# A change to a kernel

A Trainium2 kernel in Tile. Each change is traced through the code before it is run; then its result is given, and at the end why.

## The inputs

From the reference program:

~~~python
kernel_name = 'mk_gnn_preln_d4_gnn_r16_f88f90'
~~~

The reference program's inputs, by name, type and shape:

~~~text
x: float32 [6250, 128]
src: int32 [206250]
dst: int32 [206250]
edge_weight: float32 [206250]
L0_gnn_W1: float32 [128, 128]
L0_gnn_b1: float32 [128]
L0_gnn_W2: float32 [128, 128]
L0_gnn_b2: float32 [128]
L1_gnn_Wl: float32 [128, 128]
L1_gnn_bl: float32 [128]
L1_gnn_Wr: float32 [128, 128]
L1_gnn_gn_weight: float32 [128]
L1_gnn_gn_bias: float32 [128]
L1_gnn_mean_scale: float32 [128]
L2_gnn_x_clique: float32 [3125, 128]
L2_gnn_W: float32 [128, 128]
L2_gnn_b: float32 [128]
L3_gnn_W_in: float32 [128, 128]
L3_gnn_b_in: float32 [128]
L3_gnn_W_msg: float32 [128, 128]
L3_gnn_W_ih: float32 [384, 128]
L3_gnn_b_ih: float32 [384]
L3_gnn_W_hh: float32 [384, 128]
L3_gnn_b_hh: float32 [384]
L3_gnn_W_out: float32 [128, 128]
L3_gnn_b_out: float32 [128]
~~~

## The kernel

This version passes the check below. Parts that the changes do not touch are left out, as marked.

~~~python
from contextlib import ExitStack
from itertools import chain
import concourse.bass as bass
import concourse.tile as tile
from concourse import mybir
from concourse._compat import with_exitstack
from concourse.masks import make_identity
F32 = mybir.dt.float32
I32 = mybir.dt.int32
BF16 = mybir.dt.bfloat16
AF = mybir.ActivationFunctionType
ALU = mybir.AluOpType
DVE = mybir.EngineType.DVE
P = 128
D = 128
N = 6250
NB = -(-N // P)
NR = N - (NB - 1) * P
NPAD = NB * P
# ... lines 20 to 22 left out
NC = EC + 1
NQ = 3125
# ... lines 25 to 28 left out
GB = 4
GROUPS = [(g, min(GB, NB - g)) for g in range(0, NB, GB)]
EPS = 1e-5
@with_exitstack
def general(ctx: ExitStack, tc: tile.TileContext, a: dict, out: bass.AP):
    nc = tc.nc
    const = ctx.enter_context(tc.tile_pool(name="const", bufs=1))
    state = ctx.enter_context(tc.tile_pool(name="state", bufs=1))
    small = ctx.enter_context(tc.tile_pool(name="small", bufs=3))
    dram = ctx.enter_context(tc.tile_pool(name="dram", bufs=1, space=bass.MemoryType.DRAM))
    psum = ctx.enter_context(tc.tile_pool(name="psum", bufs=2, space=bass.MemoryType.PSUM))
# ... lines 40 to 47 left out
    before = const.tile([P, P], F32, name="before")
    nc.vector.tensor_scalar(before, iota_f, iota_p, None, op0=ALU.is_gt)
# ... lines 50 to 59 left out
    with tc.tile_pool(name="sort", bufs=1) as sort, tc.tile_pool(name="scan", bufs=2) as scan:
# ... lines 61 to 78 left out
        def place(key, pay, row, blocks):
# ... lines 80 to 86 left out
            for b in range(NB):
                m = scan.tile([P, NC], F32, name="mask")
                nc.vector.tensor_scalar(m, hi, float(b), None, op0=ALU.is_equal, op1=ALU.add,
                                        accum_out=count[:, b : b + 1])
            p_off = psum.tile([P, NB], F32, name="pA")
            nc.tensor.matmul(p_off, before, count, start=True, stop=True)
            first = small.tile([P, NB], F32, name="first")
# ... lines 94 to 102 left out
            p_base = psum.tile([P, NB], F32, name="pA")
# ... lines 104 to 112 left out
            iota_t = scan.tile([NB, NSTP], F32, name="run")
# ... lines 114 to 119 left out
                p_blk = psum.tile([1, 512], F32, name="pA")
# ... lines 121 to 124 left out
            slot = scan.tile([P, NC], F32, name="slot", bufs=1)
            nc.vector.memset(slot, 0.0)
            for b in range(NB):
                m = scan.tile([P, NC], F32, name="mask")
                nc.vector.tensor_scalar(m, hi, float(b), None, op0=ALU.is_equal)
                run = scan.tile([P, NC], F32, name="run")
# ... lines 131 to 139 left out
        def scatter(table, blank_dma, row, pay, edges, key):
            sync = mybir.DependencyInfo(mybir.DependencyClass.Sync, mybir.DependencyReason.DATA)
            dmas = []
            for c in range(NC):
# ... lines 144 to 149 left out
                tc.add_manual_dep(s.ins, blank_dma.ins.name, sync, reason="over the blank table")
                dmas.append(s)
            back = nc.sync.dma_start(edges, table.rearrange("(p t) k -> p t k", p=P))
            for s in dmas:
                tc.add_manual_dep(back.ins, s.ins.name, sync, reason="every row")
# ... lines 155 to 160 left out
    def weights(name, k=D, n=D):
        t = const.tile([k, n], F32, name=name)
        nc.scalar.dma_start(t, a[name])
        return t
    w1, w2, wl, wr, wc = (weights(n) for n in ("W1T", "W2T", "WlT", "WrT", "WcT"))
    w_in, w_msg, w_out = (weights(n) for n in ("W_inT", "W_msg", "W_outT"))
    w_ih, w_hh = weights("W_ihT", D, 3 * D), weights("W_hhT", D, 3 * D)
    b12, bl, b_out = weights("b12", 2), weights("bl", 1), weights("b_out", 1)
    b_in, b_ih, b_hh = weights("b_in", D, 1), weights("b_ih", D, 3), weights("b_hh", D, 3)
    b_rz = const.tile([P, 2], F32, name="b_rz")
    nc.vector.tensor_add(b_rz, b_ih[:, :2], b_hh[:, :2])
    def row_everywhere(name):
        t = const.tile([P, D], F32, name=name)
        nc.scalar.dma_start(t, a[name].to_broadcast([P, D]))
        return t
    mean_scale, gn_weight = row_everywhere("mean_scale"), row_everywhere("gn_weight")
    gn_bias, bc = row_everywhere("gn_bias"), row_everywhere("bc")
    b_res = const.tile([P, D], F32, name="b_res")
    nc.vector.tensor_add(b_res, gn_bias, bc)
    work = ctx.enter_context(tc.tile_pool(name="work", bufs=2))
    ring = ctx.enter_context(tc.tile_pool(name="ring", bufs=6))
    late = ctx.enter_context(tc.tile_pool(name="late", bufs=1))
    agg = late.tile([P, NPAD], F32, name="agg")
# ... lines 184 to 186 left out
    deg2 = late.tile([P, NB], F32, name="deg2")
    def rows(table, g, nb):
        return table[g * P : (g + nb) * P, :].rearrange("(b p) f -> p b f", p=P)
    def bcast(t, nb):
        return t[:, None, :].to_broadcast([P, nb, D])
    def flat(t):
        return t.rearrange("p b f -> p (b f)")
    def norm(g, nb, table):
        stats = small.tile([P, GB, 6], F32, name="stats")
        mv = small.tile([P, GB, 2], F32, name="mv")
        for j in range(nb):
            nc.vector.bn_stats(stats[:, j, :], x[:, g + j, :])
            nc.vector.bn_aggr(mv[:, j, :], stats[:, j, :])
        std = small.tile([P, GB], F32, name="std")
        nc.vector.tensor_scalar(std[:, :nb], mv[:, :nb, 1], EPS, None, op0=ALU.add)
        nc.scalar.activation(std[:, :nb], std[:, :nb], AF.Sqrt)
        rstd = small.tile([P, GB], F32, name="rstd")
        nc.vector.reciprocal(rstd[:, :nb], std[:, :nb])
        shift = small.tile([P, GB], F32, name="shift")
        nc.vector.scalar_tensor_tensor(shift[:, :nb], mv[:, :nb, 0], -1.0, rstd[:, :nb],
                                       op0=ALU.mult, op1=ALU.mult)
        for j in range(nb):
            nc.scalar.activation(h[:, g + j, :], x[:, g + j, :], AF.Relu,
                                 bias=shift[:, j : j + 1], scale=rstd[:, j : j + 1])
        if table is not None:
            nc.sync.dma_start(rows(table, g, nb), h[:, g : g + nb, :])
    def gather(tag, table, edges, blocks, acc, weighted, deg):
# ... lines 214 to 216 left out
        at = []
        for s in range(NST):
            if s % 4 == 0:
                _, at = nc.values_load_multi_w_load_instructions(
# ... lines 221 to 235 left out
            p = psum.tile([P, P + 1], F32, name="pS")
# ... lines 237 to 248 left out
        p = psum.tile([P, GB * P], F32, name="pT")
# ... lines 250 to 256 left out
    for g, nb in GROUPS:
# ... lines 258 to 266 left out
    for g, nb in GROUPS:
        norm(g, nb, node0)
    gather("0", node0, edges1, blocks1, agg, True, None)
    for g, nb in GROUPS:
        cols = slice(g * P, (g + nb) * P)
        w = nb * P
        pt = transposed(g, nb)
        inter = work.tile([P, GB * P], F32, name="wa")
        nc.vector.tensor_mul(inter[:, :w], agg[:, cols], pt[:, :w])
        po = psum.tile([P, GB * P], F32, name="pA")
# ... lines 277 to 281 left out
        full = work.tile([P, GB * P], F32, name="wb")
        nc.scalar.copy(full[:, :w], po[:, :w])
        leaky = work.tile([P, GB * P], F32, name="wc")
        nc.vector.scalar_tensor_tensor(leaky[:, :w], po[:, :w], 0.2, full[:, :w],
                                       op0=ALU.mult, op1=ALU.max)
        xg = flat(x[:, g : g + nb, :])
# ... lines 288 to 294 left out
    p_sum = psum.tile([P, D], F32, name="pS")
    for g, nb in GROUPS:
        w = nb * P
        pt = transposed(g, nb)
        ht = work.tile([P, GB * P], F32, name="wa")
        nc.scalar.copy(ht[:, :w], pt[:, :w])
        pa = psum.tile([P, GB * D], F32, name="pA")
        pb = psum.tile([P, GB * D], F32, name="pB")
        mean = work.tile([P, GB * D], F32, name="wb")
# ... lines 304 to 317 left out
    center = const.tile([P, D], F32, name="center")
    nc.vector.scalar_tensor_tensor(center, p_sum, 1.0 / N, mean_scale, op0=ALU.mult, op1=ALU.mult)
    p_sq = psum.tile([P, D], F32, name="pS")
    for g, nb in GROUPS:
        w = nb * P
        nc.vector.tensor_sub(f[:, g : g + nb, :], f[:, g : g + nb, :], bcast(center, nb))
        sq = work.tile([P, GB, D], F32, name="wb")
# ... lines 325 to 329 left out
    gain = const.tile([P, D], F32, name="gain")
# ... lines 331 to 334 left out
    hh = other
    for g, nb in GROUPS:
        cols = slice(g * P, (g + nb) * P)
        w = nb * P
        pa = psum.tile([P, GB * D], F32, name="pA")
        mean = work.tile([P, GB, D], F32, name="wb")
# ... lines 341 to 345 left out
        xg, hg, fg = (t[:, g : g + nb, :] for t in (x, h, f))
        nc.vector.tensor_mul(fg, fg, bcast(gain, nb))
        nc.gpsimd.tensor_tensor(hg, hg, bcast(b_res, nb), op=ALU.add)
# ... lines 349 to 353 left out
        ht = work.tile([P, GB * P], F32, name="wa")
# ... lines 355 to 358 left out
        pm = psum.tile([P, GB * D], F32, name="pA")
        for j in range(nb):
            nc.tensor.matmul(pm[:, j * D : (j + 1) * D], hh[:, (g + j) * P : (g + j + 1) * P],
                             w_msg, start=True, stop=True)
        msg = work.tile([P, GB, D], F32, name="wc")
# ... lines 364 to 366 left out
    for g, nb in GROUPS:
        cols = slice(g * P, (g + nb) * P)
        w = nb * P
        gates = []
        for i in range(2):
            pg = psum.tile([P, GB * P], F32, name="pA")
# ... lines 373 to 375 left out
            gate = work.tile([P, GB * P], F32, name=("wa", "wb")[i])
# ... lines 377 to 381 left out
        p_hn = psum.tile([P, GB * P], F32, name="pB")
# ... lines 383 to 386 left out
        new = work.tile([P, GB * P], F32, name="wc")
        nc.scalar.activation(new[:, :w], r[:, :w], AF.Tanh, bias=b_ih[:, 2:3])
        rest = hh[:, cols]
# ... lines 390 to 392 left out
        po = psum.tile([P, GB * D], F32, name="pT")
# ... lines 394 to 397 left out
        xg = flat(x[:, g : g + nb, :])
# ... lines 399 to 405 left out
WN = 2
H = P // WN
SB = 2
SW = SB * P
STRIPS = [(k, min(SB, NB - k * SB)) for k in range(-(-NB // SB))]
NS = len(STRIPS)
TW = 16
TI = 2
PW = 4
PT = 4
CB = 4
NQB = -(-NQ // P)
CHUNKS = [(g, min(CB, n - g)) for b, n in ((0, NQB), (NQB, NB)) for g in range(b, n, CB)]
NCH = len(CHUNKS)
CHUNK_OF = {g + j: (c, j) for c, (g, nb) in enumerate(CHUNKS) for j in range(nb)}
KB = 7
KQ = 5
# ... lines 423 to 425 left out
def fast(ctx: ExitStack, tc: tile.TileContext, a: dict, out: bass.AP, flag: bass.AP):
    nc = tc.nc
    const = ctx.enter_context(tc.tile_pool(name="f_const", bufs=1))
    dram = ctx.enter_context(tc.tile_pool(name="f_dram", bufs=1, space=bass.MemoryType.DRAM))
    small = ctx.enter_context(tc.tile_pool(name="f_small", bufs=3))
# ... lines 431 to 439 left out
    def weights(pool, name, k=D, n=D):
        t = pool.tile([k, n], F32, name="f_" + name)
        nc.scalar.dma_start(t, a[name])
        return t
    w1, w2, wr = (weights(const, n) for n in ("W1T", "W2T", "WrT"))
    def row_everywhere(pool, name, of):
        t = pool.tile([P, D], F32, name="f_" + name)
        nc.scalar.dma_start(t, of.to_broadcast([P, D]))
        return t
# ... lines 449 to 451 left out
    def bcast(t, nb):
        return t[:, None, :].to_broadcast([P, nb, D])
    cnt_d = dram.tile([NCH, P, CB, NB * P], BF16, name="cnt_d")
    cntT_d = dram.tile([P, NQB, NPAD], BF16, name="cntT_d")
    u_d = dram.tile([NPAD, D], F32, name="u_d")
    f_d = dram.tile([NPAD, D], F32, name="f_d")
    h_d = dram.tile([NPAD, D], F32, name="h_d")
    x_d = dram.tile([NPAD, D], F32, name="x_d")
    smp_d = dram.tile([NSMP, 1], I32, name="smp_d")
    deg_d = dram.tile([NS, P, WN], F32, name="deg_d")
    def rows(table, g, nb):
        return table[g * P : (g + nb) * P, :].rearrange("(b p) f -> p b f", p=P)
# ... lines 464 to 473 left out
    def norm(xs, hs, nb):
        stats = small.tile([P, CB, 6], F32, name="f_stats")
        mv = small.tile([P, CB, 2], F32, name="f_mv")
        for j in range(nb):
            nc.vector.bn_stats(stats[:, j, :], xs[:, j, :])
            nc.vector.bn_aggr(mv[:, j, :], stats[:, j, :])
        std = small.tile([P, CB], F32, name="f_std")
        nc.vector.tensor_scalar(std[:, :nb], mv[:, :nb, 1], EPS, None, op0=ALU.add)
        yield
        nc.scalar.activation(std[:, :nb], std[:, :nb], AF.Sqrt)
        yield
        rstd = small.tile([P, CB], F32, name="f_rstd")
        nc.vector.reciprocal(rstd[:, :nb], std[:, :nb])
        shift = small.tile([P, CB], F32, name="f_shift")
        nc.vector.scalar_tensor_tensor(shift[:, :nb], mv[:, :nb, 0], -1.0, rstd[:, :nb],
                                       op0=ALU.mult, op1=ALU.mult)
        yield
        for j in range(nb):
            nc.scalar.activation(hs[:, j, :], xs[:, j, :], AF.Relu,
                                 bias=shift[:, j : j + 1], scale=rstd[:, j : j + 1])
    def split(eng, parts, src, rest):
        eng.tensor_copy(parts[0], src)
        eng.tensor_tensor(rest, src, parts[0], op=ALU.subtract)
        eng.tensor_copy(parts[1], rest)
        eng.tensor_tensor(parts[2], rest, parts[1], op=ALU.subtract)
    def halves(eng, parts, src):
        eng.tensor_copy(parts[0], src)
        eng.tensor_tensor(parts[1], src, parts[0], op=ALU.subtract)
    with ExitStack() as bx:
        def pool(name, bufs):
            return bx.enter_context(tc.tile_pool(name="b_" + name, bufs=bufs))
        keep = pool("keep", 1)
        psum = bx.enter_context(tc.tile_pool(name="b_psum", bufs=1, space=bass.MemoryType.PSUM))
        smp = keep.tile([P, NSMP], mybir.dt.int16, name="smp")
        with tc.tile_pool(name="b_first", bufs=1) as first:
# ... lines 509 to 527 left out
        pay, hot, work = pool("pay", 2), pool("hot", 2), pool("work", 1)
        edge = pool("edge", 2)
        cnts, turned, once = pool("cnts", 2), pool("turned", 3), pool("once", 1)
# ... lines 531 to 534 left out
        def prepare(k):
# ... lines 536 to 539 left out
            at = small.tile([P, 1], F32, name="at")
# ... lines 541 to 544 left out
            line = once.tile([P, P], I32, name="line")
# ... lines 546 to 557 left out
            same = once.tile([P, P], BF16, name="same")
# ... lines 559 to 561 left out
            for h, half in halves_of:
# ... lines 563 to 566 left out
                node = small.tile([P, 1], F32, name="node")
# ... lines 568 to 571 left out
                yield
                here = deg[:, k, h : h + 1]
                nc.vector.tensor_scalar(same[:, half], dst[:, half], node, None, op0=ALU.is_equal,
                                        op1=ALU.add, accum_out=here)
# ... lines 576 to 579 left out
            yield
            nc.vector.tensor_scalar(same[:, half], dst[:, half], node, None, op0=ALU.is_equal,
                                    op1=ALU.add, accum_out=deg[:, k, WN - 1 : WN])
            for (h, half), node in zip(halves_of, nodes):
                nc.vector.tensor_scalar(other[:, half], dst[:, half], node, float(2 * P),
                                        op0=ALU.not_equal, op1=ALU.mult)
            sb = once.tile([P, P], I32, name="sb")
            nc.vector.tensor_scalar(sb, src, 7, None, op0=ALU.arith_shift_right)
            nc.vector.tensor_tensor(vals[:, 1, :], other, sb, op=ALU.add)
            sl = once.tile([P, P], I32, name="sl")
            nc.vector.tensor_scalar(sl, src, P - 1, None, op0=ALU.bitwise_and)
            nc.vector.tensor_copy(vals[:, 0, :], sl)
            rest = once.tile([P, P], F32, name="rest")
            split(nc.gpsimd, [vals[:, i, :] for i in (2, 3, 4)], wgt, rest)
            yield
# ... lines 595 to 598 left out
            parts = pay.tile([P, P // TI, 3, TI], BF16, name="by_edge")
            for t, i in ((keys, 0), (parts, 2)):
                to = pv[:, i : i + t.shape[2], :].rearrange("p i (q t) -> p q i t", t=TI)
                nc.scalar.copy(t, to)
            by_edge = keys, parts
            yield by_edge
        tq = TW // TI
        def one_hots(by_edge, t0):
            of = slice(t0 // TI, t0 // TI + tq)
            keys, parts = (t[:, of, :, None, :] for t in by_edge)
            def at(i, n):
                return keys[:, :, i].to_broadcast([P, tq, n, TI])
            def count_up(n):
                return iota[:, None, :n, :].to_broadcast([P, tq, n, TI])
# ... lines 613 to 616 left out
            nc.vector.tensor_tensor(k_hot[:, :, 1:], k_hot[:, :, :1].to_broadcast([P, tq, 3, NB, TI]),
                                    parts.to_broadcast([P, tq, 3, NB, TI]), op=ALU.mult)
            return s_hot, k_hot
        def count(w0, hots, cnt, edge_w):
            s_hot, k_hot = hots
            pk = psum.tile([P, WN, 512], F32, name="pK", bufs=3)
            for i in range(PW):
                (u, t), o = divmod(w0 % TW + i, TI), 2 * NB * i
                for j in (0, 2, 3):
                    for h in range(WN):
                        r = slice(h * H, (h + 1) * H)
                        if j:
                            to, rhs = slice(o + NB, o + 2 * NB), k_hot[r, u, j, :, t]
                        else:
                            to, rhs = slice(o, o + 2 * NB), k_hot[r, u, :2, :, t]
# ... lines 632 to 635 left out
            for i, m in enumerate((cnt[:, :, n0 % P : n0 % P + nn], edge_w[:, :, n0 : n0 + nn])):
                nc.scalar.copy(m.rearrange("p b (i h) -> p b i h", h=WN), by_block[:, i])
        def turn():
            kept = None
            for g in range(NQB):
                c, i = CHUNK_OF[g]
                for q in range(0, NB, 7):
                    tt = turned.tile([P, 7, P], BF16, name="tt")
                    nc.sync.dma_start_transpose(tt, cnt_d[c, :, i, q * P : (q + 7) * P])
                    if kept:
                        nc.sync.dma_start(*kept)
                    kept = cntT_d[:, g, q * P : (q + 7) * P], flat(tt)
                    yield
            nc.sync.dma_start(*kept)
        pieces = -(-SW // (WN * PW * PT))
        def layer0(k, nb, edge_w):
            g, w = k * SB, nb * P
            pl = psum.tile([P, SW], F32, name="pL")
            for i in range(pieces):
# ... lines 655 to 657 left out
                if i + 1 == pieces:
                    agg = work.tile([P, SW], F32, name="agg")
                    nc.scalar.copy(agg[:, :w], pl[:, :w])
                    ends.append(finish0(g, nb, agg))
                yield
        def finish0(g, nb, agg):
# ... lines 664 to 667 left out
            inter = work.tile([P, SW], F32, name="inter")
            nc.vector.tensor_mul(inter[:, :w], agg[:, :w], pt[:, :w])
            xs = work.tile([P, SB, D], F32, name="xs0")
            load_x(xs, g, nb)
            yield
            po = psum.tile([P, SW], F32, name="pD")
            for j in range(nb):
                s = slice(j * P, (j + 1) * P)
                nc.tensor.matmul(po[:, s], agg[:, s], w1, start=True, stop=False)
                nc.tensor.matmul(po[:, s], inter[:, s], w2, start=False, stop=True)
            full = work.tile([P, SW], F32, name="full")
            nc.vector.tensor_add(full[:, :w].rearrange("p (b f) -> p b f", f=D),
                                 po[:, :w].rearrange("p (b f) -> p b f", f=D), bcast(b12, nb))
            nc.vector.scalar_tensor_tensor(full[:, :w], full[:, :w], 0.2, full[:, :w],
                                           op0=ALU.mult, op1=ALU.max)
            nc.vector.tensor_add(flat(xs[:, :nb, :]), flat(xs[:, :nb, :]), full[:, :w])
            h1 = work.tile([P, SB, D], F32, name="h1")
            yield from norm(xs, h1, nb)
            nc.gpsimd.tensor_tensor(xs[:, :nb, :], xs[:, :nb, :], h1[:, :nb, :], op=ALU.add)
            nc.sync.dma_start(rows(u_d, g, nb), xs[:, :nb, :])
            nc.sync.dma_start(rows(h_d, g, nb), h1[:, :nb, :])
            yield
# ... lines 690 to 692 left out
            ht = work.tile([P, SW], F32, name="ht0")
            nc.scalar.copy(ht[:, :w], pt[:, :w])
            yield
            pf = psum.tile([P, SW], F32, name="pD")
            for j in range(nb):
                s = slice(j * P, (j + 1) * P)
                nc.tensor.matmul(pf[:, s], ht[:, s], wr, start=True, stop=True)
            fs = work.tile([P, SB, D], F32, name="fs")
            nc.vector.tensor_add(fs[:, :nb, :], pf[:, :w].rearrange("p (b f) -> p b f", f=D),
                                 bcast(bl, nb))
            nc.sync.dma_start(rows(f_d, g, nb), fs[:, :nb, :])
        for by_edge in prepare(0):
            pass
        before, ends, hots, turns = norms(), [], one_hots(by_edge, 0), turn()
        edges = prepare(1)
        next(edges)
        def strip(k, nb):
            nonlocal before, edges, by_edge, hots
            edge_w = edge.tile([P, NB, SW], F32, name="edge_w")
            end = ends.pop() if ends else iter(())
            last, piece, following = nb * P // WN, 0, None
            for w0 in range(0, last, PW):
                if w0 % TW == 0:
                    now, t1 = hots, w0 + TW
                    if t1 < last:
                        hots = one_hots(by_edge, t1)
                    elif following:
                        hots = one_hots(following, 0)
                if w0 * WN % P == 0:
                    cnt = cnts.tile([P, NB, P], BF16, name="cnt")
                count(w0, now, cnt, edge_w)
                g, w1 = k * SB + w0 * WN // P, w0 + PW
                if w1 * WN % P == 0:
                    c, i = CHUNK_OF[g]
                    nc.sync.dma_start(cnt_d[c, :, i, :], flat(cnt))
                if w1 % (PW * PT) and w1 < last:
                    continue
                if piece != 6:
                    next(end, None)
                if piece in (1, 3, 5):
                    next(edges, None)
                elif piece == 6:
                    following = next(edges, None)
                next(before, None)
                if piece == 7 and k + 2 < NS:
                    edges = prepare(k + 2)
                    next(edges)
                if k and piece < 8:
                    next(turns, None)
                piece += 1
            by_edge = following
            for _ in chain(before, end):
                pass
            before = layer0(k, nb, edge_w)
        strip(*STRIPS[0])
        with tc.manual_schedule():
            for k, nb in STRIPS[1:-1]:
                strip(k, nb)
        strip(*STRIPS[-1])
        end = ends.pop()
        for _ in before:
            next(end, None)
        for _ in chain(end, ends.pop(), turns):
            pass
        nc.sync.dma_start(deg_d.rearrange("s p w -> p s w"), deg)
        found = small.tile([P, 1], F32, name="found")
        nc.vector.tensor_reduce(found, deg, axis=mybir.AxisListType.XY, op=ALU.add)
        p_all = psum.tile([1, 1], F32, name="pL")
        nc.tensor.matmul(p_all, found, ones[:, :1], start=True, stop=True)
        nc.vector.tensor_copy(flag, p_all)
    late = ctx.enter_context(tc.tile_pool(name="f_late", bufs=1))
    ring = ctx.enter_context(tc.tile_pool(name="f_ring", bufs=3))
# ... lines 765 to 846 stand in the diff
            nc.gpsimd.tensor_tensor(total[:, :full, :], total[:, :full, :], blocks[:, :full, :], op=ALU.add)
        if full < nb:
            last = total[:NR, full, :]
            nc.gpsimd.tensor_tensor(last, last, blocks[:NR, full, :], op=ALU.add)
    def over_all(total):
        p = psum.tile([P, D], F32, name="pS")
# ... lines 853 to 921 stand in the diff
                                           inv2[:, g + j : g + j + 1], x[:, j, :],
                                           op0=ALU.mult, op1=ALU.add)
# ... lines 924 to 983 stand in the diff
            nc.sync.dma_start(rows(out, g, nb), x[:, :nb, :])
        else:
# ... lines 986 to 991 stand in the diff
        flag = keep.tile([1, 1], I32, name="flag")
        fast(tc, a, out, flag)
        found = nc.values_load(flag[0:1, 0:1], min_val=0, max_val=2 * E,
                               skip_runtime_bounds_check_because="a count of edges, each at most twice")
        with tc.If(found != E):
            general(tc, a, out)
def kernel(**inputs):
    import numpy as np
    import concourse.bacc as bacc
    from concourse.bass_utils import run_bass_kernel_spmd
    v = {k: np.asarray(t) for k, t in inputs.items()}
    arrays = {
        "x": v["x"],
        "src": v["src"],
        "dst": v["dst"],
        "edge_weight": v["edge_weight"],
        "W1T": v["L0_gnn_W1"].T,
        "W2T": v["L0_gnn_W2"].T,
        "b12": np.stack([v["L0_gnn_b1"], v["L0_gnn_b2"]]),
        "WlT": v["L1_gnn_Wl"].T,
        "WrT": v["L1_gnn_Wr"].T,
        "bl": v["L1_gnn_bl"][None, :],
        "gn_weight": v["L1_gnn_gn_weight"][None, :],
        "gn_bias": v["L1_gnn_gn_bias"][None, :],
        "mean_scale": v["L1_gnn_mean_scale"][None, :],
        "x_clique": v["L2_gnn_x_clique"],
        "WcT": v["L2_gnn_W"].T,
        "bc": v["L2_gnn_b"][None, :],
        "W_inT": v["L3_gnn_W_in"].T,
        "b_in": v["L3_gnn_b_in"][:, None],
        "W_msg": v["L3_gnn_W_msg"],
        "W_ihT": v["L3_gnn_W_ih"].T,
        "b_ih": v["L3_gnn_b_ih"].reshape(3, D).T,
        "W_hhT": v["L3_gnn_W_hh"].T,
        "b_hh": v["L3_gnn_b_hh"].reshape(3, D).T,
        "W_outT": v["L3_gnn_W_out"].T,
        "b_out": v["L3_gnn_b_out"][None, :],
    }
    arrays = {f"in_{k}": np.ascontiguousarray(t) for k, t in arrays.items()}
    nc = bacc.Bacc("TRN2", target_bir_lowering=False, num_devices=1)
    aps = {
        k[3:]: nc.dram_tensor(k, t.shape, mybir.dt.from_np(t.dtype), kind="ExternalInput").ap()
        for k, t in arrays.items()
    }
    out = nc.dram_tensor("out", (N, D), F32, kind="ExternalOutput").ap()
    with tile.TileContext(nc) as tc:
# ... lines 1038 to 1040 left out
~~~

## The check

Each version is built for the chip and then run in the instruction-level simulator with its race detector on. The run must end, and the outputs must be finite and agree with the reference within bounds. A version can fail by a data race, a semaphore race, a deadlock, NaN or inf, wrong values, a read of memory that it has not written, or a refusal by the build. The simulator fills memory that was never written with NaN and refuses most reads of bytes that still belong to an earlier tile. Tile gives a tile its slot at its first write; tiles of one tag take their slots in the order in which the code first writes them, while other ready work may be reordered; a deadlock over slots is found when the kernel is built. The race detector takes semaphore waits and drains, with what follows from them, as order. Queue order serves between TensorE's matmuls and transposes, except in the row-tile case below; on another engine it does not order a compute instruction's write after an earlier compute instruction's read, whatever the distance. It also counts as data races, when nothing orders them, two engines on one PSUM bank and 32-partition quadrant, reads included; two matmuls from different row tiles of one tiling mode into one bank and quadrant; and two Pool instructions in which different Q7 cores both read or both write the same 16 partitions, the cores being counted from each operand's start partition. A wait on an engine's compute instruction covers its earlier compute instructions. Most reads of SBUF or PSUM bytes last written under another tensor's name are refused, padding included.

## Change 1, to the kernel above

~~~diff
--- before.py
+++ after.py
@@ -765,82 +765,64 @@
     wide = ctx.enter_context(tc.tile_pool(name="f_wide", bufs=2))
     work = ctx.enter_context(tc.tile_pool(name="f_work", bufs=2))
     psum = ctx.enter_context(tc.tile_pool(name="f_psum", bufs=1, space=bass.MemoryType.PSUM))
-    def dense(parts, by_node, seen=None):
+    def dense(parts, by_node, seen=None, ahead=None):
         last, step, dve = (NB, KB, 4) if by_node else (NQB, KQ, 3)
-        for c, (g, nb) in enumerate(CHUNKS):
-            w = nb * P
-            acc = psum.tile([P, CB * P], F32, name="acc", bufs=2)
-            for q in range(0, last, step):
-                if by_node:
-                    t = ring.tile([P, CB, KB, P], BF16, name="ring")
-                    nc.sync.dma_start(t[:, :nb].rearrange("p b k n -> p b (k n)"),
-                                      cnt_d[c, :, :nb, q * P : (q + KB) * P])
-                    t = t[:, :nb].rearrange("p b k n -> p k b n")
+        def bring(c, g, nb, q):
+            if ahead and c == 0:
+                ahead(q + step)
+            if by_node:
+                t = ring.tile([P, CB, KB, P], BF16, name="ring")
+                nc.sync.dma_start(t[:, :nb].rearrange("p b k n -> p b (k n)"),
+                                  cnt_d[c, :, :nb, q * P : (q + KB) * P])
+                t = t[:, :nb].rearrange("p b k n -> p k b n")
+            else:
+                t = ring.tile([P, KQ, CB, P], BF16, name="ring")
+                nc.sync.dma_start(t[:, :, :nb].rearrange("p k b n -> p k (b n)"),
+                                  cntT_d[:, q : q + KQ, g * P : (g + nb) * P])
+                t = t[:, :, :nb]
+            some = wide.tile([P, 4, CB, P], F32R, name="some")
+            others = wide.tile([P, 3, CB, P], F32R, name="others")
+            if seen is None:
+                nc.vector.tensor_copy(some[:, :dve, :nb], t[:, :dve])
+                nc.scalar.copy(others[:, : step - dve, :nb], t[:, dve:])
+            rhs = [some[:, i, :nb] if i < dve else others[:, i - dve, :nb] for i in range(step)]
+            for i in range(step if seen is not None else 0):
+                total = seen[:, c, q + i : q + i + 1]
+                if i < dve:
+                    nc.vector.tensor_scalar(rhs[i], t[:, i], 1.0, None, op0=ALU.mult,
+                                            op1=ALU.add, accum_out=total)
                 else:
-                    t = ring.tile([P, KQ, CB, P], BF16, name="ring")
-                    nc.sync.dma_start(t[:, :, :nb].rearrange("p k b n -> p k (b n)"),
-                                      cntT_d[:, q : q + KQ, g * P : g * P + w])
-                    t = t[:, :, :nb]
-                some = wide.tile([P, 4, CB, P], F32R, name="some")
-                others = wide.tile([P, 3, CB, P], F32R, name="others")
-                if seen is None:
-                    nc.vector.tensor_copy(some[:, :dve, :nb], t[:, :dve])
-                    nc.scalar.copy(others[:, : step - dve, :nb], t[:, dve:])
-                for i in range(step):
-                    rhs = some[:, i, :nb] if i < dve else others[:, i - dve, :nb]
-                    if seen is not None:
-                        total = seen[:, c, q + i : q + i + 1]
-                        if i < dve:
-                            nc.vector.tensor_scalar(rhs, t[:, i], 1.0, None, op0=ALU.mult,
-                                                    op1=ALU.add, accum_out=total)
-                        else:
-                            nc.scalar.activation(rhs, t[:, i], AF.Copy, accum_out=total)
-                    for j in range(2):
-                        nc.tensor.matmul(acc[:, :w], parts[:, q + i, j, :], rhs,
-                                         start=q + i + j == 0, stop=q + i + j == last)
-            yield g, nb, acc
-    h_parts = late.tile([P, NB, 2, D], F32R, name="parts")
-    fh = late.tile([P, NPAD], F32, name="fh")
-    f = fh.rearrange("p (b f) -> p b f", f=D)
-    for i, (g, nb) in enumerate(GROUPS):
-        nc.sync.dma_start(f[:, g : g + nb, :], rows(h_d, g, nb))
-        halves(nc.vector, [h_parts[:, g : g + nb, i, :] for i in range(2)], f[:, g : g + nb, :])
-    deg2 = late.tile([P, NCH, NB], F32, name="deg2")
-    layer1 = dense(h_parts, True, deg2)
-    first = next(layer1)
-    for g, nb in GROUPS:
-        nc.sync.dma_start(f[:, g : g + nb, :], rows(f_d, g, nb))
-    wl, wc, w_in = (weights(late, n) for n in ("WlT", "WcT", "W_inT"))
-    w_msg, w_out = (weights(late, n) for n in ("W_msg", "W_outT"))
-    w_ih, w_hh = weights(late, "W_ihT", D, 3 * D), weights(late, "W_hhT", D, 3 * D)
-    b_in = weights(late, "b_in", D, 1)
-    b_ih, b_hh = weights(late, "b_ih", D, 3), weights(late, "b_hh", D, 3)
-    b_rz = late.tile([P, 2], F32, name="f_b_rz")
-    nc.vector.tensor_add(b_rz, b_ih[:, :2], b_hh[:, :2])
-    mean_scale, gn_weight, gn_bias, bc, b_out = (
-        row_everywhere(late, n, a[n]) for n in ("mean_scale", "gn_weight", "gn_bias", "bc", "b_out"))
-    b_res = late.tile([P, D], F32, name="f_b_res")
-    nc.vector.tensor_add(b_res, gn_bias, bc)
-    inv1 = late.tile([P, NS * SB], F32, name="inv1")
-    with nc.allow_non_contiguous_dma(reason="one number for each node, once"):
-        nc.sync.dma_start(inv1, deg_d.rearrange("s p w -> (s p w)").rearrange("(b p) -> p b", p=P))
-    nc.vector.tensor_scalar(inv1, inv1, 1.0, None, op0=ALU.max)
-    nc.vector.reciprocal(inv1, inv1)
-    q_parts = late.tile([P, NQB, 2, D], F32R, name="q_parts")
-    for g in range(0, NQB, GB):
-        nb = min(GB, NQB - g)
-        xq = work.tile([P, GB, D], F32, name="xq")
-        n = min(NQ - g * P, nb * P)
-        if n < nb * P:
-            nc.sync.dma_start(xq[:, nb - 1, :], a["x_clique"][NQ - 1 :, :].to_broadcast([P, D]))
-        if n >= P:
-            nc.sync.dma_start(xq[:, : n // P, :], rows(a["x_clique"], g, n // P))
-        if n % P:
-            nc.sync.dma_start(xq[: n % P, nb - 1, :], a["x_clique"][NQ - n % P :, :])
-        halves(nc.gpsimd, [q_parts[:, g : g + nb, i, :] for i in range(2)], xq[:, :nb, :])
-    last_row = late.tile([P, 1], F32, name="last_row")
-    with nc.allow_non_contiguous_dma(reason="one row, once"):
-        nc.sync.dma_start(last_row, a["x_clique"][NQ - 1 :, :].rearrange("o f -> f o"))
+                    nc.scalar.activation(rhs[i], t[:, i], AF.Copy, accum_out=total)
+            return rhs
+        steps = [(c, g, nb, q) for c, (g, nb) in enumerate(CHUNKS) for q in range(0, last, step)]
+        ready = bring(*steps[0])
+        yield
+        for n, (c, g, nb, q) in enumerate(steps):
+            now = ready
+            if n + 1 < len(steps):
+                ready = bring(*steps[n + 1])
+            if q == 0:
+                acc = psum.tile([P, CB * P], F32, name="acc", bufs=2)
+            for i in range(step):
+                for j in range(2):
+                    nc.tensor.matmul(acc[:, : nb * P], parts[:, q + i, j, :], now[i],
+                                     start=q + i + j == 0, stop=q + i + j == last)
+            yield (g, nb, acc) if q + step == last else None
+    running, waiting = [], []
+    def between(free=True):
+        running[:] = [work for work in running if next(work, work) is not work]
+        if free and waiting and len(running) < 3:
+            running.append(waiting.pop(0))
+    def run(layer, end, chores=()):
+        chores = iter(chores)
+        for done in layer:
+            between()
+            for chore in next(chores, ()):
+                chore()
+            if done:
+                work = end(*done)
+                next(work)
+                waiting.append(work)
     def over_nodes(total, blocks, g, nb):
         full = nb if g + nb < NB else nb - 1
         if full:
@@ -853,69 +835,127 @@
         for j in range(CB):
             nc.tensor.matmul(p, ones, total[:, j, :], start=j == 0, stop=j == CB - 1)
         return p
+    h_parts = late.tile([P, NB, 2, D], F32R, name="parts")
+    fh = late.tile([P, NPAD], F32, name="fh")
+    f = fh.rearrange("p (b f) -> p b f", f=D)
+    to_split = list(GROUPS)
+    def h_up_to(q):
+        while to_split and to_split[0][0] < q:
+            g, nb = to_split.pop(0)
+            nc.sync.dma_start(f[:, g : g + nb, :], rows(h_d, g, nb))
+            halves(nc.vector, [h_parts[:, g : g + nb, i, :] for i in range(2)], f[:, g : g + nb, :])
+    deg2 = late.tile([P, NCH, NB], F32, name="deg2")
+    inv1 = late.tile([P, NS * SB], F32, name="inv1")
+    wl, wc, w_in, w_msg, w_out = (late.tile([P, D], F32, name="f_" + n)
+                                  for n in ("WlT", "WcT", "W_inT", "W_msg", "W_outT"))
+    w_ih, w_hh = (late.tile([P, 3 * D], F32, name="f_" + n) for n in ("W_ihT", "W_hhT"))
+    b_in = late.tile([P, 1], F32, name="f_b_in")
+    b_ih, b_hh = (late.tile([P, 3], F32, name="f_" + n) for n in ("b_ih", "b_hh"))
+    b_rz = late.tile([P, 2], F32, name="f_b_rz")
+    mean_scale, gn_weight, gn_bias, bc, b_out = (
+        late.tile([P, D], F32, name="f_" + n) for n in ("mean_scale", "gn_weight", "gn_bias", "bc", "b_out"))
+    b_res = late.tile([P, D], F32, name="f_b_res")
+    def load(t, n):
+        return lambda: nc.sync.dma_start(t, a[n])
+    def load_row(t, n):
+        return lambda: nc.sync.dma_start(t, a[n].to_broadcast([P, D]))
+    def inverse_degrees():
+        with nc.allow_non_contiguous_dma(reason="one number for each node, once"):
+            nc.sync.dma_start(inv1, deg_d.rearrange("s p w -> (s p w)").rearrange("(b p) -> p b", p=P))
+        nc.vector.tensor_scalar(inv1, inv1, 1.0, None, op0=ALU.max)
+        nc.vector.reciprocal(inv1, inv1)
+    def load_f(g, nb):
+        return lambda: nc.sync.dma_start(f[:, g : g + nb, :], rows(f_d, g, nb))
+    q_parts = late.tile([P, NQB, 2, D], F32R, name="q_parts")
+    def load_q(g):
+        def go():
+            nb = min(GB, NQB - g)
+            xq = work.tile([P, GB, D], F32, name="xq", bufs=1)
+            n = min(NQ - g * P, nb * P)
+            if n < nb * P:
+                nc.sync.dma_start(xq[:, nb - 1, :], a["x_clique"][NQ - 1 :, :].to_broadcast([P, D]))
+            if n >= P:
+                nc.sync.dma_start(xq[:, : n // P, :], rows(a["x_clique"], g, n // P))
+            if n % P:
+                nc.sync.dma_start(xq[: n % P, nb - 1, :], a["x_clique"][NQ - n % P :, :])
+            halves(nc.gpsimd, [q_parts[:, g : g + nb, i, :] for i in range(2)], xq[:, :nb, :])
+        return go
+    last_row = late.tile([P, 1], F32, name="last_row")
+    def load_last():
+        with nc.allow_non_contiguous_dma(reason="one row, once"):
+            nc.sync.dma_start(last_row, a["x_clique"][NQ - 1 :, :].rearrange("o f -> f o"))
     f_sum = late.tile([P, CB, D], F32, name="f_sum")
-    nc.gpsimd.memset(f_sum, 0.0)
-    for g, nb, acc in chain((first,), layer1):
-        w = nb * P
-        agg = work.tile([P, CB * P], F32, name="wa")
+    sq_sum = late.tile([P, CB, D], F32, name="sq_sum")
+    center, gain, last_out = (late.tile([P, D], F32, name=n) for n in ("center", "gain", "last_out"))
+    inv2, to_last = (late.tile([P, NB], F32, name=n) for n in ("inv2", "to_last"))
+    last_rows = late.tile([P, P], F32, name="last_rows")
+    def copied(acc, w):
+        agg = work.tile([P, CB * P], F32, name="wa", bufs=5)
         nc.scalar.copy(agg[:, :w], acc[:, :w])
+        return agg
+    def times(agg, weight, nb):
         pa = psum.tile([P, CB * D], F32, name="pA")
         for j in range(nb):
             s = slice(j * D, (j + 1) * D)
-            nc.tensor.matmul(pa[:, s], agg[:, s], wl, start=True, stop=True)
+            nc.tensor.matmul(pa[:, s], agg[:, s], weight, start=True, stop=True)
+        return pa
+    def end1(g, nb, acc):
+        agg = copied(acc, nb * P)
+        yield
+        pa = times(agg, wl, nb)
         for j in range(nb):
             nc.vector.scalar_tensor_tensor(f[:, g + j, :], pa[:, j * D : (j + 1) * D],
                                            inv1[:, g + j : g + j + 1], f[:, g + j, :],
                                            op0=ALU.mult, op1=ALU.add)
+        yield
         fg = flat(f[:, g : g + nb, :])
         nc.scalar.activation(fg, fg, AF.Gelu)
         over_nodes(f_sum, f[:, g : g + nb, :], g, nb)
-    p_sum = over_all(f_sum)
-    center = late.tile([P, D], F32, name="center")
-    nc.vector.scalar_tensor_tensor(center, p_sum, 1.0 / N, mean_scale, op0=ALU.mult, op1=ALU.mult)
-    last_rows = late.tile([P, P], F32, name="last_rows")
-    nc.vector.tensor_copy(last_rows, last_row.to_broadcast([P, P]))
-    p_last = psum.tile([P, D], F32, name="pS")
-    nc.tensor.matmul(p_last, last_rows, wc, start=True, stop=True)
-    last_out = late.tile([P, D], F32, name="last_out")
-    nc.scalar.copy(last_out, p_last)
-    inv2 = late.tile([P, NB], F32, name="inv2")
-    by_source = deg2.rearrange("p d s -> p s d")
-    nc.vector.tensor_reduce(inv2, by_source, axis=mybir.AxisListType.X, op=ALU.add)
-    nc.vector.tensor_scalar(inv2, inv2, 1.0, None, op0=ALU.max)
-    nc.vector.reciprocal(inv2, inv2)
-    to_last = late.tile([P, NB], F32, name="to_last")
-    nc.vector.tensor_reduce(to_last, by_source[:, :, -(-NQB // CB) :], axis=mybir.AxisListType.X, op=ALU.add)
-    nc.vector.tensor_mul(to_last, to_last, inv2)
-    sq_sum = late.tile([P, CB, D], F32, name="f_sum")
-    nc.gpsimd.memset(sq_sum, 0.0)
-    for g, nb in GROUPS:
-        nc.vector.tensor_sub(f[:, g : g + nb, :], f[:, g : g + nb, :], bcast(center, nb))
-        sq = work.tile([P, GB, D], F32, name="wb")
-        nc.scalar.activation(sq[:, :nb, :], f[:, g : g + nb, :], AF.Square)
-        over_nodes(sq_sum, sq, g, nb)
-    p_sq = over_all(sq_sum)
-    gain = late.tile([P, D], F32, name="gain")
-    nc.vector.tensor_scalar(gain, p_sq, 1.0 / N, EPS, op0=ALU.mult, op1=ALU.add)
-    nc.scalar.activation(gain, gain, AF.Sqrt)
-    nc.vector.reciprocal(gain, gain)
-    nc.vector.tensor_mul(gain, gain, gn_weight)
-    m_parts = late.tile([P, NB, 2, D], F32R, name="parts")
+    def graph_norm():
+        yield
+        yield
+        p_sum = over_all(f_sum)
+        nc.vector.scalar_tensor_tensor(center, p_sum, 1.0 / N, mean_scale, op0=ALU.mult, op1=ALU.mult)
+        yield
+        nc.vector.tensor_copy(last_rows, last_row.to_broadcast([P, P]))
+        p_last = psum.tile([P, D], F32, name="pS")
+        nc.tensor.matmul(p_last, last_rows, wc, start=True, stop=True)
+        nc.scalar.copy(last_out, p_last)
+        for i, (g, nb) in enumerate(GROUPS):
+            nc.vector.tensor_sub(f[:, g : g + nb, :], f[:, g : g + nb, :], bcast(center, nb))
+            sq = work.tile([P, GB, D], F32, name="wb", bufs=3)
+            nc.scalar.activation(sq[:, :nb, :], f[:, g : g + nb, :], AF.Square)
+            over_nodes(sq_sum, sq, g, nb)
+            if i % 2:
+                yield
+        by_source = deg2.rearrange("p d s -> p s d")
+        nc.vector.tensor_reduce(inv2, by_source, axis=mybir.AxisListType.X, op=ALU.add)
+        nc.vector.tensor_scalar(inv2, inv2, 1.0, None, op0=ALU.max)
+        nc.vector.reciprocal(inv2, inv2)
+        nc.vector.tensor_reduce(to_last, by_source[:, :, -(-NQB // CB) :], axis=mybir.AxisListType.X, op=ALU.add)
+        nc.vector.tensor_mul(to_last, to_last, inv2)
+        yield
+        yield
+        p_sq = over_all(sq_sum)
+        nc.vector.tensor_scalar(gain, p_sq, 1.0 / N, EPS, op0=ALU.mult, op1=ALU.add)
+        nc.scalar.activation(gain, gain, AF.Sqrt)
+        yield
+        nc.vector.reciprocal(gain, gain)
+        nc.vector.tensor_mul(gain, gain, gn_weight)
+    m_parts = h_parts
     hh = fh
-    for g, nb, acc in dense(q_parts, False):
+    def end2(g, nb, acc):
         w = nb * P
         cols = slice(g * P, g * P + w)
-        agg = work.tile([P, CB * P], F32, name="wa")
-        nc.scalar.copy(agg[:, :w], acc[:, :w])
-        pa = psum.tile([P, CB * D], F32, name="pA")
-        for j in range(nb):
-            s = slice(j * D, (j + 1) * D)
-            nc.tensor.matmul(pa[:, s], agg[:, s], wc, start=True, stop=True)
-        x = work.tile([P, CB, D], F32, name="x")
+        agg = copied(acc, w)
+        yield
+        pa = times(agg, wc, nb)
+        x = work.tile([P, CB, D], F32, name="x", bufs=3)
         xg, fg = x[:, :nb, :], f[:, g : g + nb, :]
         nc.sync.dma_start(xg, rows(u_d, g, nb))
         nc.gpsimd.tensor_tensor(xg, xg, bcast(b_res, nb), op=ALU.add)
         nc.vector.tensor_mul(fg, fg, bcast(gain, nb))
+        yield
         nc.vector.tensor_add(xg, xg, fg)
         for j in range(nb):
             nc.vector.scalar_tensor_tensor(x[:, j, :], pa[:, j * D : (j + 1) * D],
@@ -924,60 +964,73 @@
             nc.vector.scalar_tensor_tensor(x[:, j, :], last_out,
                                            to_last[:, g + j : g + j + 1], x[:, j, :],
                                            op0=ALU.mult, op1=ALU.add)
-        h = work.tile([P, CB, D], F32, name="wb")
-        for _ in norm(xg, h, nb):
+        h = work.tile([P, CB, D], F32, name="wb", bufs=3)
+        steps = norm(xg, h, nb)
+        next(steps)
+        yield
+        next(steps)
+        yield
+        for _ in steps:
             pass
         nc.gpsimd.tensor_tensor(xg, xg, bcast(b_out, nb), op=ALU.add)
         nc.sync.dma_start(rows(x_d, g, nb), xg)
+        yield
         pt = psum.tile([P, CB * P], F32, name="pT")
         for j in range(nb):
             nc.tensor.transpose(pt[:, j * P : (j + 1) * P], h[:, j, :], ident)
         ht = work.tile([P, CB * P], F32, name="wc")
         nc.scalar.copy(ht[:, :w], pt[:, :w])
+        yield
         ph = psum.tile([P, CB * P], F32, name="pB")
         nc.tensor.matmul(ph[:, :w], w_in, ht[:, :w], start=True, stop=True)
         nc.scalar.activation(hh[:, cols], ph[:, :w], AF.Identity, bias=b_in)
-        pm = psum.tile([P, CB * D], F32, name="pT")
+        yield
+        pm = psum.tile([P, CB * D], F32, name="pM")
         for j in range(nb):
             nc.tensor.matmul(pm[:, j * D : (j + 1) * D], hh[:, (g + j) * P : (g + j + 1) * P],
                              w_msg, start=True, stop=True)
         msg = work.tile([P, CB, D], F32, name="wd")
         nc.scalar.copy(flat(msg[:, :nb, :]), pm[:, :w])
+        yield
         halves(nc.vector, [m_parts[:, g : g + nb, i, :] for i in range(2)], msg[:, :nb, :])
-    for g, nb, acc in dense(m_parts, True):
+    def end3(g, nb, acc):
         w = nb * P
         cols = slice(g * P, g * P + w)
-        agg = work.tile([P, CB * P], F32, name="wa")
-        nc.scalar.copy(agg[:, :w], acc[:, :w])
-        gates = []
+        agg = copied(acc, w)
+        yield
+        gates, r_z = [], ("pA", "pM")
         for i in range(2):
-            pg = psum.tile([P, CB * P], F32, name="pA")
+            pg = psum.tile([P, CB * P], F32, name=r_z[i])
             s = slice(i * D, (i + 1) * D)
             nc.tensor.matmul(pg[:, :w], w_ih[:, s], agg[:, :w], start=True, stop=False)
             nc.tensor.matmul(pg[:, :w], w_hh[:, s], hh[:, cols], start=False, stop=True)
-            gate = work.tile([P, CB * P], F32, name=("wb", "wc")[i])
+            gate = work.tile([P, CB * P], F32, name=("wb", "wc")[i], bufs=3 - i)
             nc.scalar.activation(gate[:, :w], pg[:, :w], AF.Sigmoid, bias=b_rz[:, i : i + 1])
             gates.append(gate)
         r, z = gates
+        yield
+        p_hn = psum.tile([P, CB * P], F32, name="pT")
+        nc.tensor.matmul(p_hn[:, :w], w_hh[:, 2 * D :], hh[:, cols], start=True, stop=True)
         p_in = psum.tile([P, CB * P], F32, name="pB")
         nc.tensor.matmul(p_in[:, :w], w_ih[:, 2 * D :], agg[:, :w], start=True, stop=True)
-        p_hn = psum.tile([P, CB * P], F32, name="pT")
-        nc.tensor.matmul(p_hn[:, :w], w_hh[:, 2 * D :], hh[:, cols], start=True, stop=True)
         nc.vector.scalar_tensor_tensor(r[:, :w], p_hn[:, :w], b_hh[:, 2:3], r[:, :w],
                                        op0=ALU.add, op1=ALU.mult)
         nc.vector.tensor_add(r[:, :w], r[:, :w], p_in[:, :w])
+        yield
         new = work.tile([P, CB * P], F32, name="wd")
         nc.scalar.activation(new[:, :w], r[:, :w], AF.Tanh, bias=b_ih[:, 2:3])
+        x = work.tile([P, CB, D], F32, name="x", bufs=3)
+        nc.sync.dma_start(x[:, :nb, :], rows(x_d, g, nb))
+        yield
         keep_h = hh[:, cols]
         nc.vector.tensor_sub(keep_h, keep_h, new[:, :w])
         nc.vector.tensor_mul(keep_h, keep_h, z[:, :w])
         nc.vector.tensor_add(new[:, :w], new[:, :w], keep_h)
+        yield
         po = psum.tile([P, CB * D], F32, name="pA")
         for j in range(nb):
             o = po[:, j * D : (j + 1) * D]
             nc.tensor.matmul(o, new[:, j * P : (j + 1) * P], w_out, start=True, stop=True)
-        x = work.tile([P, CB, D], F32, name="x")
-        nc.sync.dma_start(x[:, :nb, :], rows(x_d, g, nb))
         xg = flat(x[:, :nb, :])
         nc.vector.tensor_add(xg, xg, po[:, :w])
         if g + nb < NB:
@@ -986,6 +1039,47 @@
             if nb > 1:
                 nc.sync.dma_start(rows(out, g, nb - 1), x[:, : nb - 1, :])
             nc.sync.dma_start(out[(NB - 1) * P :, :], x[:NR, nb - 1, :])
+    with tc.manual_schedule():
+        n1 = NB // KB
+        chores = [[] for _ in range(NCH * n1)]
+        chores[0] += [load(wl, "WlT"), lambda: nc.gpsimd.memset(f_sum, 0.0)]
+        chores[1] += [inverse_degrees, lambda: nc.gpsimd.memset(sq_sum, 0.0)]
+        for c, (g, nb) in enumerate(CHUNKS):
+            chores[c * n1 + (5 if c == 0 else 2)].append(load_f(g, nb))
+        for i, g in enumerate(range(0, NQB, GB)):
+            chores[(i + 2) * n1 + 4].append(load_q(g))
+        for i, (t, n) in enumerate(((wc, "WcT"), (w_in, "W_inT"), (w_msg, "W_msg"), (w_out, "W_outT"),
+                                    (w_ih, "W_ihT"), (w_hh, "W_hhT"), (b_in, "b_in"), (b_ih, "b_ih"),
+                                    (b_hh, "b_hh"))):
+            chores[(i + 2) * n1].append(load(t, n))
+        for i, (t, n) in enumerate(((mean_scale, "mean_scale"), (gn_weight, "gn_weight"),
+                                    (gn_bias, "gn_bias"), (bc, "bc"), (b_out, "b_out"))):
+            chores[(i + 2) * n1 + 6].append(load_row(t, n))
+        chores[8 * n1 + 5].append(load_last)
+        chores[11 * n1].append(lambda: nc.vector.tensor_add(b_rz, b_ih[:, :2], b_hh[:, :2]))
+        chores[11 * n1 + 2].append(lambda: nc.vector.tensor_add(b_res, gn_bias, bc))
+        run(dense(h_parts, True, deg2, h_up_to), end1, chores)
+        running.extend(waiting)
+        running.append(graph_norm())
+        waiting.clear()
+        layer2 = dense(q_parts, False)
+        next(layer2)
+        normed = running[-1]
+        for done in layer2:
+            between(normed not in running)
+            if done:
+                work_2 = end2(*done)
+                next(work_2)
+                waiting.append(work_2)
+        layer3 = dense(m_parts, True)
+        next(layer3)
+        def rest():
+            while running or waiting:
+                between()
+        while waiting or len(running) > 2:
+            between()
+        run(layer3, end3, [[]] * 4 + [[rest]])
+        rest()
 def gnn_kernel(tc: tile.TileContext, a: dict, out: bass.AP):
     nc = tc.nc
     with tc.tile_pool(name="flag", bufs=1) as keep:
~~~

### Trace

1. Diff in order.
- `dense`: the load and convert part becomes `bring`, issued one step ahead of the matmuls; tags `ring` (3), `some`/`others` (2), PSUM `acc` (2); a first bare `yield`.
- `between`/`run`: a hand scheduler for generators.
- `late` tiles (weights, rows, `inv1`, `sq_sum`, `center` and others) are declared early, and their loads become chores. `sq_sum` gets its own tile. `xq` takes one buffer.
- `end1`, `graph_norm`, `end2`, `end3` become generators; `wa` 5, `wb` 3, `x` 3; new PSUM tag `pM`; `m_parts = h_parts`.
- A `manual_schedule` block drives layers 1 to 3.

2. Constants. NB = 49, NR = 106, NQB = 25. CHUNKS has 7 entries (0,4)…(24,1) and 6 entries (25,4)…(45,4), so NCH = 13. n1 = 7, giving 91 chore lists. The largest indices are `load_f` 12·7+2 = 86, `load_q` 8·7+4 = 60, weights 10·7 = 70, rows 6·7+6 = 48, then 61, 77 and 79. All lie inside 91. `dense` yields 92 times, and `next(chores, ())` covers the extra one.

3. PSUM banks: `acc` 2, `pA`, `pS`, `pT`, `pB`, `pM` one each, 7 of the 8 banks the Trainium skill's PSUM page gives. Each tile is at most 512 fp32, one bank.

4. SBUF bytes per partition.
- `late`: parts 50176, fh 25088, q_parts 25600, deg2 2548, five weights 2560, two wide weights 3072, five rows 2560, b_res 512, three results 1536, last_rows 512, inv1 200, inv2/to_last 392, two sums 4096. With small padded tiles this is about 119100.
- `ring` 3·7168 = 21504. `wide` 2·(8192+6144) = 28672.
- `work`: wa 10240, wb 6144, x 6144, wc 4096, wd 4096, xq 2048 = 32768.
- Together about 202050, against about 208 KiB, leaving about 10800. Printed `f_const` weights take 1536, and rows, identity, ones and iota of the left-out lines seem to add a few tiles of 512. `f_small` is about 1 KiB. Some const lines are left out, so the sum cannot be closed exactly; what is printed fits.

5. Is `h_parts` written before its matmuls? `bring(*steps[0])` calls `ahead(7)`, which splits groups 0 and 4 (blocks 0–7); matmuls at q = 0 read blocks 0–6. Step 1 calls `ahead(14)`, splitting 8 and 12. The last of chunk 0 calls `ahead(49)`, splitting block 48. Every later chunk finds all blocks written.

6. Does `load_f` overwrite an h that is not yet split? Chunk 0 loads f blocks 0–3 at chore 5, after `ahead(7)` has split them. Chunk 1's load is chore 9, after yield 6 has split everything. Chunk c finishes at yield 7(c+1), after its load at 7c+2. `wl` (chore 0) and `inv1` (chore 1) precede `end1`'s second stage, and `f_sum`'s memset is chore 0.

7. Slots of `wide` under program order: at trip n, `ready` takes the second slot while `now` holds the first; the matmuls of n are traced before `bring(n+2)` needs that slot. At n = 0, a middle n = 45 and the last n = 90 (no bring) at most two are live. `ring` is read only in its own `bring`. `acc` of a chunk is copied by `next(work)` right at its final yield, so two suffice.

8. Layer 1 end: `end1` needs two `between` calls after its copy, and chunks finish 7 apart, so only the last one remains. `running` becomes [end1 of chunk 12, graph_norm]. In call 1 `end1` does its matmuls and `graph_norm` yields; in call 2 `end1` runs Gelu and `over_nodes` and finishes, before `graph_norm`'s second yield. `p_sum` is built in call 3. Thus `f_sum` is complete.

9. `graph_norm`: calls 4–9 do groups 0–11, call 10 does group 12 and reads all of `deg2`, whose 91 slices were written in layer 1. Call 12 makes `p_sq`, call 13 ends. `between(normed not in running)` keeps `end2` bodies out until call 14, so `gain`, `to_last` and centred f precede their readers. Each `pS` tile is consumed before the next one.

10. Could `end2` deadlock over single-buffer tags? Works finish copies at trips 5, 10, 15. Work 1 is appended at call 14 and runs stage 1 at 15; work 2 runs stage 1 at 16, work 3 at 17. `pA` lives from stage 1 to stage 2. At call 16 `running` is walked oldest first, so work 1's stage 2 reads `pA` before work 2 writes a new one. `x` lives through stage 4 with at most three running; `wb` from stage 4 to 5, with three slots. The norm's small tiles (3 slots) end at stage 4: at call 18 work 1 ends them before work 3 starts. `wc` 5 to 6, `wd` 7 to 8, and `pT`, `pB`, `pM` live inside one stage. `wa` peaks at three or four held of five. No first write waits for a later release.

11. Does `m_parts = h_parts` or `hh = fh` destroy live data? Layer 1's matmuls are all traced before any `end2`, and layer 2 reads `q_parts`, whose last chore is 60. `hh[:, cols]` is written in stage 6, after that chunk's f was read in stages 1 and 2, and after `graph_norm` finished.

12. Does layer 3 read stale `m_parts`? Trip 65 finishes work 13. Work 12 was appended at call 61. After call 66 `waiting` is empty and `running` is [12, 13] (blocks 41–44, 45–48). Trips 0–4 of layer 3 read blocks 0–34, all written. The chore at index 4 is `rest`, after which both are drained. Trips 5 and 6 then read 35–41 and 42–48. The early `bring` only reads `cnt_d`. This closes in the code's order.

13. `end3` takes five calls, chunks finish seven apart, and `rest()` drains the last. `pA` for the r gate is consumed before `po`; `pM` is free. `bufs=3 - i` gives `wb` 3 and `wc` 2, matching the other uses. `x_d` rows were stored by `end2` before, and `agg` is last read in stage 2.

14. Operands: GpSimd touches only SBUF (`over_nodes`, `halves` of `xq`, the adds of `b_res` and `b_out`, memsets), as the Trainium skill's PSUM page requires. `xq` for g = 24 has n = 53: all rows are filled by the broadcast, then 53 overwritten. `b_rz` is formed at chore 77 after `b_hh` at 70, `b_res` at 79 after `bc` at 41. Closures take `g`, `nb`, `t`, `n` as arguments, so no late binding; the name `work` in `run` and the comprehension is local and leaves the pool alone.

15. Weighing: no fault was met. The riskiest new access is the layer 3 matmul on `m_parts` while two `end2` works are open, closed by `[[]] * 4 + [[rest]]`; next is `pA` with one slot, closed by oldest-first walking in `between`. SBUF is tight with a few const lines unseen. The forecast is a pass.

Verdict before the run: it passes the check (chance of passing: 85 in 100).

### Result

The version passed the check.

## Why change 1 passed

A near version deadlocked:

~~~text
DeadlockException: Deadlock detected!
Tile x_30627 (needed by I-30628, InstDMACopy from kernel.py::955) is waiting for a slot of tag 'x' (without tag= or offset=, a tile's tag is its name) of pool 'f_work' (bufs=2); all of that tag's slots are held by x_30529, x_30579.
If the tiles on a line above must be live at the same time, raise bufs= for their tag or give some of them another tag.
  line 1129, in kernel: with tile.TileContext(nc) as tc:
~~~

From that version to this one:

~~~diff
--- before.py
+++ after.py
@@ -924,5 +924,5 @@
         for i, (g, nb) in enumerate(GROUPS):
             nc.vector.tensor_sub(f[:, g : g + nb, :], f[:, g : g + nb, :], bcast(center, nb))
-            sq = work.tile([P, GB, D], F32, name="wb")
+            sq = work.tile([P, GB, D], F32, name="wb", bufs=3)
             nc.scalar.activation(sq[:, :nb, :], f[:, g : g + nb, :], AF.Square)
             over_nodes(sq_sum, sq, g, nb)
@@ -951,5 +951,5 @@
         yield
         pa = times(agg, wc, nb)
-        x = work.tile([P, CB, D], F32, name="x")
+        x = work.tile([P, CB, D], F32, name="x", bufs=3)
         xg, fg = x[:, :nb, :], f[:, g : g + nb, :]
         nc.sync.dma_start(xg, rows(u_d, g, nb))
@@ -965,5 +965,5 @@
                                            to_last[:, g + j : g + j + 1], x[:, j, :],
                                            op0=ALU.mult, op1=ALU.add)
-        h = work.tile([P, CB, D], F32, name="wb")
+        h = work.tile([P, CB, D], F32, name="wb", bufs=3)
         steps = norm(xg, h, nb)
         next(steps)
@@ -1005,5 +1005,5 @@
             nc.tensor.matmul(pg[:, :w], w_ih[:, s], agg[:, :w], start=True, stop=False)
             nc.tensor.matmul(pg[:, :w], w_hh[:, s], hh[:, cols], start=False, stop=True)
-            gate = work.tile([P, CB * P], F32, name=("wb", "wc")[i])
+            gate = work.tile([P, CB * P], F32, name=("wb", "wc")[i], bufs=3 - i)
             nc.scalar.activation(gate[:, :w], pg[:, :w], AF.Sigmoid, bias=b_rz[:, i : i + 1])
             gates.append(gate)
@@ -1020,5 +1020,5 @@
         new = work.tile([P, CB * P], F32, name="wd")
         nc.scalar.activation(new[:, :w], r[:, :w], AF.Tanh, bias=b_ih[:, 2:3])
-        x = work.tile([P, CB, D], F32, name="x")
+        x = work.tile([P, CB, D], F32, name="x", bufs=3)
         nc.sync.dma_start(x[:, :nb, :], rows(x_d, g, nb))
         yield
@@ -1074,9 +1074,11 @@
         layer3 = dense(m_parts, True)
         next(layer3)
+        def rest():
+            while running or waiting:
+                between()
         while waiting or len(running) > 2:
             between()
-        run(layer3, end3)
-        while running or waiting:
-            between()
+        run(layer3, end3, [[]] * 4 + [[rest]])
+        rest()
 def gnn_kernel(tc: tile.TileContext, a: dict, out: bass.AP):
     nc = tc.nc
~~~

The riskiest place is the `x` tag of `end2`. The tile is first written by `nc.sync.dma_start(xg, rows(u_d, g, nb))` in stage 1 and last read by the `x_d` store in stage 4. `len(running) < 3` lets three works run one call apart. After `graph_norm` ends at call 13, the first three reach stage 1 at calls 15, 16 and 17, and work 1 reaches stage 4 only at 18. Three slots are therefore held at once, which `bufs=3` supplies.

The near version had two slots. Its message shows a load at line 955, which the hunk places in `end2`, waiting while two earlier `x` tiles hold both slots. Under `tc.manual_schedule()` the release stands later in the order than the load, so nothing can free it. This rule comes from the code and the message. The `h` tile of tag `wb` does not need three slots: it is first written in stage 4 and last read in stage 5.

`[[]] * 4 + [[rest]]` closes another fault. Without it the last `end2` writes blocks 45–48 of `m_parts` at trip 7 of layer 3 (counted from 0, as in step 12), after the matmuls of trip 6 read them. The build deadlock hid that; not run.

On a chip. No chip run of this version is shown, and a pass in the simulator leaves that open.

The trace in hindsight. The forecast was right. Step 10 decided it, by walking the works call by call with three slots for `x`; step 12 closed the `m_parts` order.

These five counts are false. Step 5: the last call "`ahead(49)`, splitting block 48"; it splits groups 44 and 48, blocks 44–48. Step 9: "whose 91 slices"; there are 91 steps but 13·49 = 637 one-column slices. Step 10: "`wa` peaks at three or four held of five"; it peaks at two in `end2`, since work 1 reads its copy at call 15 before work 3's copy is made. Steps 8 and 13: "two `between` calls after its copy" and "five calls" leave out the call that only moves the work from `waiting` to `running`; it is three for `end1` and six for `end3`, still within the seven trips between chunks, and two only for the last `end1`, which `running.extend(waiting)` puts in directly.

Step 4 rested on left-out const lines; the pass settles that space suffices.

To carry over. When generators are interleaved under a manual schedule, count for each tag how many works stand between its first write and last read at one call, and check that each producer's last stage precedes the next layer's read.
